# A change to a kernel

A Trainium2 kernel in raw Bass. Each change is traced through the code before it is run; then its result is given, and at the end why.

## The inputs

From the reference program:

~~~python
kernel_name = 'mk_dlrm_tower_d1_rec_r8_3a6094'
~~~

The reference program's inputs, by name, type and shape:

~~~text
r_dense_features: float32 [512, 128]
ids: int32 [512, 26]
tbl_0: float32 [1000, 128]
tbl_1: float32 [125000, 128]
tbl_2: float32 [12500, 128]
tbl_3: float32 [12500, 128]
tbl_4: float32 [1000, 128]
tbl_5: float32 [12500, 128]
tbl_6: float32 [1250, 128]
tbl_7: float32 [1000, 128]
tbl_8: float32 [1000, 128]
tbl_9: float32 [1250, 128]
tbl_10: float32 [1000, 128]
tbl_11: float32 [1250, 128]
tbl_12: float32 [1250, 128]
tbl_13: float32 [12500, 128]
tbl_14: float32 [12500, 128]
tbl_15: float32 [12500, 128]
tbl_16: float32 [1000, 128]
tbl_17: float32 [1250, 128]
tbl_18: float32 [1000, 128]
tbl_19: float32 [1000, 128]
tbl_20: float32 [1250, 128]
tbl_21: float32 [1250, 128]
tbl_22: float32 [1000, 128]
tbl_23: float32 [1250, 128]
tbl_24: float32 [1000, 128]
tbl_25: float32 [1000, 128]
W_top1: float32 [607, 512]
b_top1: float32 [512]
W_top2: float32 [512, 256]
b_top2: float32 [256]
W_top3: float32 [256, 1]
~~~

## The kernel

This version passes the check below.

~~~python
import concourse.bass as bass
from concourse import mybir
from contextlib import ExitStack
B, F, D = 512, 26, 128
P = 128
TILES = B // P
H1, H2 = 512, 256
VOCAB = 1000
MATCHED = [0, 4, 7, 8, 16, 18, 19, 22, 24]
GATHERED = [f for f in range(F) if f not in MATCHED]
NM, NG = len(MATCHED), len(GATHERED)
NV = F + 1
SLOT_VECTORS = [0] + [1 + f for f in MATCHED] + [1 + f for f in GATHERED]
G0 = 1 + NM
SLOTS = 32
ROWS = 8
TP = VOCAB // ROWS
MASKS = 8
CA = 13
NA1, NA2 = NV - 1, NV - 1 - CA
PAIRS1 = CA * NA1
PAIRS = PAIRS1 + (NV - 1 - CA) * NA2
KC = 4
KP = -(-PAIRS // KC)
GJ = 8
GROUPS = [list(range(NG))[i:i + 4] for i in range(0, NG, 4)]
C_BATCHES = [(0, 8), (8, 13), (13, 21), (21, 26)]
def pair_rows():
    out = []
    for c in range(NV - 1):
        for a in range(c + 1, NV):
            n = c * NA1 + a - 1 if c < CA else PAIRS1 + (c - CA) * NA2 + a - CA - 1
            u, v = sorted((SLOT_VECTORS[c], SLOT_VECTORS[a]))
            row = D + v - 1 if u == 0 else D + F + (u - 1) * F - u * (u - 1) // 2 + v - u - 1
            out.append((n // KP, n % KP, row))
    return out
def program(nc, dense, ids, ids_row, tables, w1p, w1, b1, w2, b2, w3, out):
    fp32, f32r, i32 = mybir.dt.float32, mybir.dt.float32r, mybir.dt.int32
    ALU, ACT = mybir.AluOpType, mybir.ActivationFunctionType
    ctx = ExitStack()
    with ctx:
        def sb(name, shape, dt=fp32):
            return ctx.enter_context(nc.sbuf_tensor(name, shape, dt))
        def ps(name, shape):
            return ctx.enter_context(nc.psum_tensor(name, shape, fp32))
        def sem(name):
            return ctx.enter_context(nc.semaphore(name))
        ident = sb("ident", [P, P])
        row_no = sb("row_no", [TP, ROWS])
        idx = sb("idx", [P, TILES, F], i32)
        idsb = sb("idsb", [TP, NM, B], i32)
        raw = sb("raw", [TP, 2, ROWS * D])
        hi = [sb(f"hi{i}", [TP, ROWS * D], f32r) for i in range(2)]
        lo = [sb(f"lo{i}", [TP, ROWS * D], f32r) for i in range(2)]
        mask = [sb(f"mask{i}", [TP, B], f32r) for i in range(MASKS)]
        rows = sb("rows", [P, TILES, NG, D])
        dense_sb = sb("dense_sb", [P, TILES, D])
        embT = sb("embT", [P, B, SLOTS])
        denseT = sb("denseT", [P, TILES, 4, P // 4])
        gram = sb("gram", [P, NV - 1, P // 4])
        pairs = sb("pairs", [P, KC * KP])
        pairsT = sb("pairsT", [KP, KC, P])
        w1_sb = sb("w1_sb", [P, KC, H1])
        w1a = sb("w1a", [P, H1])
        w1b = sb("w1b", [P, H1])
        w1d = sb("w1d", [P, H1])
        w2_sb = sb("w2_sb", [P, H1 // P, H2])
        w3_sb = sb("w3_sb", [P, H2 // P])
        b1_sb = sb("b1_sb", [P, H1 // P])
        b2_sb = sb("b2_sb", [P, H2 // P])
        h1 = sb("h1", [P, H1 // P, P])
        h2 = sb("h2", [P, H2 // P, P])
        y = sb("y", [1, B])
        bank = ps("bank", [P, 2, 512])
        wide = ps("wide", [P, 2, GJ, P])
        h1_ps = ps("h1_ps", [P, H1 // P, P])
        h2_ps = ps("h2_ps", [P, 4, P])
        ids_in = sem("ids_in")
        idsb_in = [sem(f"idsb_in{m}") for m in range(NM)]
        raw_in = [sem("raw_in0"), sem("raw_in1")]
        dense_in = sem("dense_in")
        w1_in = sem("w1_in")
        w_in = sem("w_in")
        rows_in = [[sem(f"rows_in{t}_{g}") for g in range(len(GROUPS))] for t in range(TILES)]
        ident_zero = sem("ident_zero")
        ident_ready = sem("ident_ready")
        row_no_ready = sem("row_no_ready")
        spare_ready = sem("spare_ready")
        w1d_ready = sem("w1d_ready")
        hi_ready = sem("hi_ready")
        lo_ready = sem("lo_ready")
        mask_ready = sem("mask_ready")
        mask_used = sem("mask_used")
        bank_full = sem("bank_full")
        bank_moved = [sem("bank_moved0"), sem("bank_moved1")]
        wide_full = sem("wide_full")
        wide_moved = [sem("wide_moved0"), sem("wide_moved1")]
        h1_full = sem("h1_full")
        h1_moved = sem("h1_moved")
        h2_full = sem("h2_full")
        h2_moved = sem("h2_moved")
        y_full = sem("y_full")
        y_moved = sem("y_moved")
        out_done = sem("out_done")
        steps = [("dense", 0, 0)] + [("match", m, 0) for m in range(NM)]
        back = [[("turn", 0)], [("turn", 1)], [("turn", 2), ("turn", 3)], [("pairsT", 0), ("layer1", 0)],
                [("layer2", 0), ("layer3", 0)]]
        for t in range(TILES):
            for g in range(len(GROUPS)):
                steps.append(("fields", t, g))
                if t:
                    steps += [(kind, t - 1, k) for kind, k in back[g]] if g < len(back) else []
            if t:
                for part in back[len(GROUPS):]:
                    steps += [(kind, t - 1, k) for kind, k in part]
            steps += [("gram", t, k) for k in range(P // 4 // GJ)]
        for part in back:
            steps += [(kind, TILES - 1, k) for kind, k in part]
        BANK = ("dense", "match", "fields", "pairsT")
        WIDE = ("gram", "turn")
        bank_steps = [s for s in steps if s[0] in BANK]
        wide_steps = [s for s in steps if s[0] in WIDE]
        def bank_no(step):
            return bank_steps.index(step)
        def wide_no(step):
            return wide_steps.index(step)
        def wait_bank_moved(eng, n):
            eng.wait_ge(bank_moved[n % 2], n // 2 + 1)
        def wait_wide_moved(eng, n):
            eng.wait_ge(wide_moved[n % 2], 2 * (n // 2 + 1))
        def wait_bank_full(eng, step):
            if step[0] == "match":
                eng.wait_ge(mask_used, ROWS * (step[1] + 1))
            else:
                eng.wait_ge(bank_full, [s for s in bank_steps if s[0] != "match"].index(step) + 1)
        def fields_move(t, g):
            group = GROUPS[g]
            n = bank_no(("fields", t, g)) % 2
            dst = embT[:, t * P:(t + 1) * P, G0 + group[0]:G0 + group[0] + len(group)].rearrange("p b f -> p f b")
            return dst, bank[:, n, 0:len(group) * P].rearrange("p (f b) -> p f b", b=P)
        def gram_moves(t, k):
            n = wide_no(("gram", t, k)) % 2
            out = []
            for s in range(4):
                q = slice(SLOTS * s, SLOTS * (s + 1))
                src = wide[q, n, :, 0:4 * (NV - 1)].rearrange("p j (s c) -> p c j s", s=4)[:, :, :, s]
                out.append((gram[q, :, k * GJ:(k + 1) * GJ], src))
            return out
        def turn_moves(t, k):
            n = wide_no(("turn", t, k)) % 2
            c0, c1 = C_BATCHES[k]
            a0, na, at = (1, NA1, c0 * NA1) if c0 < CA else (CA + 1, NA2, PAIRS1 + (c0 - CA) * NA2)
            out = []
            for s in range(4):
                dst = pairs[32 * s:32 * (s + 1), at:at + (c1 - c0) * na].rearrange("p (c a) -> p c a", a=na)
                out.append((dst, wide[0:32, n, 0:c1 - c0, SLOTS * s + a0:SLOTS * s + NV]))
            return out
        block = ctx.enter_context(nc.Block())
        @block.sync
        def _(sp):
            sp.dma_start(idx[:, :, :], ids.rearrange("(t p) f -> p t f", p=P)).then_inc(ids_in, 16)
            for m, f in enumerate(MATCHED):
                if m >= 2:
                    sp.wait_ge(hi_ready, m - 1)
                    sp.wait_ge(lo_ready, m - 1)
                table = tables[f].rearrange("(p r) d -> p (r d)", r=ROWS)
                full = TP // 16 * 16
                sp.dma_start(raw[0:full, m % 2, :], table[0:full, :]).then_inc(raw_in[m % 2], 16)
                sp.dma_start(raw[full:TP, m % 2, :], table[full:TP, :]).then_inc(raw_in[m % 2], 16)
                if m == 0:
                    sp.dma_start(dense_sb[:, :, :], dense.rearrange("(t p) d -> p t d", p=P)).then_inc(dense_in, 16)
            sp.dma_start(w1_sb[:, :, :], w1p.rearrange("p (k n) -> p k n", k=KC)).then_inc(w_in, 16)
            sp.dma_start(w1a[:, :], w1[0:D, :]).then_inc(w1_in, 16)
            sp.dma_start(w1b[:, :], w1[D + F + F * (F - 1) // 2:, :]).then_inc(w1_in, 16)
            sp.dma_start(w2_sb[:, :, :], w2.rearrange("(k p) n -> p k n", p=P)).then_inc(w_in, 16)
            with nc.allow_non_contiguous_dma(reason="small vectors laid on partitions"):
                sp.dma_start(w3_sb[:, :], w3.rearrange("(k p) o -> p (k o)", p=P)).then_inc(w_in, 16)
                sp.dma_start(b1_sb[:, :], b1.rearrange("(k p) -> p k", p=P)).then_inc(w_in, 16)
                sp.dma_start(b2_sb[:, :], b2.rearrange("(k p) -> p k", p=P)).then_inc(w_in, 16)
            sp.wait_ge(y_moved, TILES)
            sp.dma_start(out.rearrange("b o -> o b"), y[:, :]).then_inc(out_done, 16)
            sp.wait_ge(out_done, 16)
        @block.gpsimd
        def _(pool):
            nc.gpsimd.iota(row_no[:, :], pattern=[[1, ROWS]], base=0, channel_multiplier=ROWS,
                           allow_small_or_imprecise_dtypes=True).then_inc(row_no_ready, 1)
            nc.gpsimd.memset(ident[:, :], 0.0).then_inc(ident_zero, 1)
            pool.wait_ge(ident_zero, 1)
            nc.gpsimd.affine_select(out=ident[:, :], in_=ident[:, :], compare_op=ALU.not_equal, fill=1.0, base=0,
                                    pattern=[[-1, P]], channel_multiplier=1).then_inc(ident_ready, 1)
            pool.wait_ge(ids_in, 16)
            for t in range(TILES):
                for g, group in enumerate(GROUPS):
                    for n in group:
                        f = GATHERED[n]
                        pool.indirect_dma_start(
                            out=rows[:, t, n, :], out_offset=None, in_=tables[f],
                            in_offset=bass.IndirectOffsetOnAxis(ap=idx[:, t, f:f + 1], axis=0),
                        ).then_inc(rows_in[t][g], 16)
        @block.scalar
        def _(act):
            for m, f in enumerate(MATCHED):
                act.dma_start(idsb[:, m, :], ids_row[m:m + 1, :].to_broadcast([TP, B])).then_inc(idsb_in[m], 16)
            def split(m):
                act.wait_ge(raw_in[m % 2], 32 * (m // 2 + 1))
                if m >= 2:
                    act.wait_ge(mask_used, ROWS * (m - 1))
                nc.scalar.activation(hi[m % 2][:, :], raw[:, m % 2, :], ACT.Copy).then_inc(hi_ready, 1)
            def move_bank(step, dst, src):
                n = bank_no(step)
                wait_bank_full(act, step)
                nc.scalar.activation(dst, src, ACT.Copy).then_inc(bank_moved[n % 2], 1)
            def move_wide(step, pieces, share=1):
                n = wide_no(step)
                act.wait_ge(wide_full, n + 1)
                for dst, src in pieces:
                    last = nc.scalar.activation(dst, src, ACT.Copy)
                last.then_inc(wide_moved[n % 2], share)
            split(0)
            for kind, t, k in steps:
                step = (kind, t, k)
                if kind == "dense":
                    src = bank[:, bank_no(step) % 2, :]
                    wait_bank_full(act, step)
                    nc.scalar.activation(denseT[:, :, :, :], src.rearrange("p (t j s) -> p t s j", s=4, t=TILES),
                                         ACT.Copy)
                    move_bank(step, embT[:, :, 0], src)
                elif kind == "match":
                    if t + 1 < NM:
                        split(t + 1)
                    move_bank(step, embT[:, :, 1 + t], bank[:, bank_no(step) % 2, :])
                elif kind == "fields" and bank_no(step) % 2 == 0:
                    dst, src = fields_move(t, k)
                    move_bank(step, dst, src)
                elif kind == "gram":
                    move_wide(step, gram_moves(t, k)[0:2])
                elif kind == "turn" and k % 2 == 0:
                    move_wide(step, turn_moves(t, k), 2)
                elif kind == "layer1":
                    act.wait_ge(h1_full, t + 1)
                    if t == 0:
                        act.wait_ge(w_in, 16 * 5)
                    for o in range(H1 // P):
                        last = nc.scalar.activation(h1[:, o, :], h1_ps[:, o, :], ACT.Relu, bias=b1_sb[:, o:o + 1])
                    last.then_inc(h1_moved, 1)
        @block.vector
        def _(dve):
            def masks(m):
                dve.wait_ge(idsb_in[m], 16)
                for r in range(ROWS):
                    n = m * ROWS + r
                    if n >= MASKS:
                        dve.wait_ge(mask_used, n - MASKS + 1)
                    nc.vector.tensor_scalar(mask[n % MASKS][:, :], idsb[:, m, :], row_no[:, r:r + 1], None,
                                            ALU.is_equal).then_inc(mask_ready, 1)
            def split(m):
                dve.wait_ge(hi_ready, m + 1)
                if m >= 2:
                    dve.wait_ge(mask_used, ROWS * (m - 1))
                nc.vector.tensor_tensor(lo[m % 2][:, :], raw[:, m % 2, :], hi[m % 2][:, :].bitcast(fp32),
                                        ALU.subtract).then_inc(lo_ready, 1)
            def move_bank(step, dst, src):
                n = bank_no(step)
                wait_bank_full(dve, step)
                nc.vector.tensor_copy(dst, src).then_inc(bank_moved[n % 2], 1)
            def move_wide(step, pieces, share=1):
                n = wide_no(step)
                dve.wait_ge(wide_full, n + 1)
                for dst, src in pieces:
                    last = nc.vector.tensor_copy(dst, src)
                last.then_inc(wide_moved[n % 2], share)
            nc.vector.memset(embT[:, :, NV:SLOTS], 0.0).then_inc(spare_ready, 1)
            if KC * KP > PAIRS:
                nc.vector.memset(pairs[:, PAIRS:KC * KP], 0.0).then_inc(spare_ready, 1)
            dve.wait_ge(row_no_ready, 1)
            for kind, t, k in steps:
                step = (kind, t, k)
                if kind == "match":
                    split(t)
                    masks(t)
                elif kind == "fields":
                    if t == 0 and k == 0:
                        dve.wait_ge(w1_in, 32)
                        nc.vector.tensor_tensor(w1d[:, :], w1a[:, :], w1b[:, :], ALU.add).then_inc(w1d_ready, 1)
                    if bank_no(step) % 2 == 1:
                        dst, src = fields_move(t, k)
                        move_bank(step, dst, src)
                elif kind == "gram":
                    move_wide(step, gram_moves(t, k)[2:4])
                elif kind == "turn" and k % 2 == 1:
                    move_wide(step, turn_moves(t, k), 2)
                elif kind == "pairsT":
                    move_bank(step, pairsT[:, :, :],
                              bank[0:KP, bank_no(step) % 2, :].rearrange("p (k b) -> p k b", b=P))
                elif kind == "layer2":
                    dve.wait_ge(h2_full, t + 1)
                    if t == 0:
                        dve.wait_ge(w_in, 16 * 5)
                    for o in range(H2 // P):
                        last = nc.vector.tensor_scalar(h2[:, o, :], h2_ps[:, o, :], b2_sb[:, o:o + 1], 0.0, ALU.add,
                                                       ALU.max)
                    last.then_inc(h2_moved, 1)
                elif kind == "layer3":
                    dve.wait_ge(y_full, t + 1)
                    nc.vector.tensor_copy(y[:, t * P:(t + 1) * P].rearrange("o (j s) -> o s j", s=4),
                                          h2_ps[0:1, 2, :].rearrange("o (s j) -> o s j", s=4)).then_inc(y_moved, 1)
        @block.tensor
        def _(pe):
            def bank_turn(step):
                n = bank_no(step)
                if n >= 2:
                    wait_bank_moved(pe, n - 2)
                return n % 2
            def wide_turn(step):
                n = wide_no(step)
                if n >= 2:
                    wait_wide_moved(pe, n - 2)
                return n % 2
            for kind, t, k in steps:
                step = (kind, t, k)
                if kind == "dense":
                    pe.wait_ge(ident_ready, 1)
                    pe.wait_ge(dense_in, 16)
                    n = bank_turn(step)
                    for i in range(TILES):
                        last = nc.tensor.transpose(bank[:, n, i * P:(i + 1) * P], dense_sb[:, i, :], ident[:, :])
                    last.then_inc(bank_full, 1)
                elif kind == "match":
                    n = bank_turn(step)
                    pe.wait_ge(lo_ready, t + 1)
                    for r in range(ROWS):
                        pe.wait_ge(mask_ready, t * ROWS + r + 1)
                        m = mask[(t * ROWS + r) % MASKS][:, :]
                        nc.tensor.matmul(bank[:, n, :], hi[t % 2][:, r * D:(r + 1) * D], m,
                                         start=(r == 0), stop=False)
                        last = nc.tensor.matmul(bank[:, n, :], lo[t % 2][:, r * D:(r + 1) * D], m,
                                                start=False, stop=(r == ROWS - 1))
                        last.then_inc(mask_used, 1)
                elif kind == "fields":
                    pe.wait_ge(rows_in[t][k], 16 * len(GROUPS[k]))
                    n = bank_turn(step)
                    for i, g in enumerate(GROUPS[k]):
                        last = nc.tensor.transpose(bank[:, n, i * P:(i + 1) * P], rows[:, t, g, :], ident[:, :])
                    last.then_inc(bank_full, 1)
                elif kind == "gram":
                    if k == 0:
                        u = bank_no(("fields", t, len(GROUPS) - 1))
                        wait_bank_moved(pe, u)
                        wait_bank_moved(pe, u - 1)
                        if t == 0:
                            pe.wait_ge(spare_ready, 1)
                    n = wide_turn(step)
                    for j in range(GJ):
                        b = t * P + 4 * (k * GJ + j)
                        last = nc.tensor.matmul(wide[:, n, j, 0:4 * (NV - 1)],
                                                embT[:, b:b + 4, :].rearrange("p s a -> p (s a)"),
                                                embT[:, b:b + 4, 0:NV - 1], start=True, stop=True)
                    last.then_inc(wide_full, 1)
                elif kind == "turn":
                    if k == 0:
                        u = wide_no(("gram", t, P // 4 // GJ - 1))
                        wait_wide_moved(pe, u)
                        wait_wide_moved(pe, u - 1)
                    n = wide_turn(step)
                    c0, c1 = C_BATCHES[k]
                    for c in range(c0, c1):
                        last = nc.tensor.transpose(wide[0:32, n, c - c0, :], gram[:, c, :], ident[:, :])
                    last.then_inc(wide_full, 1)
                elif kind == "pairsT":
                    u = wide_no(("turn", t, len(C_BATCHES) - 1))
                    wait_wide_moved(pe, u)
                    wait_wide_moved(pe, u - 1)
                    if t == 0:
                        pe.wait_ge(spare_ready, 2)
                    n = bank_turn(step)
                    for i in range(KC):
                        last = nc.tensor.transpose(bank[0:KP, n, i * P:(i + 1) * P], pairs[:, i * KP:(i + 1) * KP],
                                                   ident[:, :])
                    last.then_inc(bank_full, 1)
                elif kind == "layer1":
                    wait_bank_moved(pe, bank_no(("pairsT", t, 0)))
                    if t == 0:
                        pe.wait_ge(w_in, 16 * 5)
                        pe.wait_ge(w1d_ready, 1)
                    else:
                        pe.wait_ge(h1_moved, t)
                    x = denseT[:, t, :, :].rearrange("p s j -> p (s j)")
                    for o in range(H1 // P):
                        cols = slice(o * P, (o + 1) * P)
                        nc.tensor.matmul(h1_ps[:, o, :], w1d[:, cols], x, start=True, stop=False)
                        for i in range(KC):
                            last = nc.tensor.matmul(h1_ps[:, o, :], w1_sb[0:KP, i, cols], pairsT[:, i, :],
                                                    start=False, stop=(i == KC - 1))
                    last.then_inc(h1_full, 1)
                elif kind == "layer2":
                    pe.wait_ge(h1_moved, t + 1)
                    if t:
                        pe.wait_ge(y_moved, t)
                    for o in range(H2 // P):
                        for i in range(H1 // P):
                            last = nc.tensor.matmul(h2_ps[:, o, :], w2_sb[:, i, o * P:(o + 1) * P], h1[:, i, :],
                                                    start=(i == 0), stop=(i == H1 // P - 1))
                    last.then_inc(h2_full, 1)
                elif kind == "layer3":
                    pe.wait_ge(h2_moved, t + 1)
                    for i in range(H2 // P):
                        last = nc.tensor.matmul(h2_ps[0:1, 2, :], w3_sb[:, i:i + 1], h2[:, i, :],
                                                start=(i == 0), stop=(i == H2 // P - 1))
                    last.then_inc(y_full, 1)
def kernel(**inputs):
    import numpy as np
    import concourse.bacc as bacc
    from concourse import mybir
    from concourse.bass_utils import run_bass_kernel_spmd as run
    nc = bacc.Bacc("TRN2", target_bir_lowering=False, num_devices=1)
    data = {name: np.ascontiguousarray(a) for name, a in inputs.items()}
    data["ids_row"] = np.ascontiguousarray(data["ids"].T[MATCHED])
    w1p = np.zeros((P, KC, H1), data["W_top1"].dtype)
    chunk, part, row = (list(x) for x in zip(*pair_rows()))
    w1p[part, chunk] = data["W_top1"][row]
    data["w1p"] = w1p.reshape(P, KC * H1)
    arrays, h = {}, {}
    for name, a in data.items():
        arrays[name + "_in"] = a
        h[name] = nc.dram_tensor(name + "_in", a.shape, mybir.dt.from_np(a.dtype), kind="ExternalInput").ap()
    out = nc.dram_tensor("y_out", (B, 1), mybir.dt.float32, kind="ExternalOutput").ap()
    program(nc, h["r_dense_features"], h["ids"], h["ids_row"], [h[f"tbl_{f}"] for f in range(F)], h["w1p"],
            h["W_top1"], h["b_top1"], h["W_top2"], h["b_top2"], h["W_top3"], out)
    r = run(nc, [arrays], core_ids=[0])
    return r.results[0]["y_out"]
~~~

## The check

Each version is built for the chip and then run in the instruction-level simulator with its race detector on. The run must end, and the outputs must be finite and agree with the reference within bounds. A version can fail by a data race, a semaphore race, a deadlock, NaN or inf, wrong values, a read of memory that it has not written, or a refusal by the build. The simulator fills memory that was never written with NaN and refuses most reads of bytes that still belong to an earlier tile.

## Change 1, to the kernel above

~~~diff
--- before.py
+++ after.py
@@ -6,7 +6,7 @@
 TILES = B // P
 H1, H2 = 512, 256
 VOCAB = 1000
-MATCHED = [0, 4, 7, 8, 16, 18, 19, 22, 24]
+MATCHED = [0, 4, 7, 8, 16, 18, 19]
 GATHERED = [f for f in range(F) if f not in MATCHED]
 NM, NG = len(MATCHED), len(GATHERED)
 NV = F + 1
@@ -16,25 +16,28 @@
 ROWS = 8
 TP = VOCAB // ROWS
 MASKS = 8
-CA = 13
-NA1, NA2 = NV - 1, NV - 1 - CA
-PAIRS1 = CA * NA1
-PAIRS = PAIRS1 + (NV - 1 - CA) * NA2
-KC = 4
-KP = -(-PAIRS // KC)
-GJ = 8
+HALF = NV // 2
+MERGED = HALF + 1
+KC = -(-MERGED // 4)
+KX = [len(range(x, MERGED, 4)) for x in range(4)]
+KROWS = [SLOTS * min(4, MERGED - 4 * g) for g in range(KC)]
 GROUPS = [list(range(NG))[i:i + 4] for i in range(0, NG, 4)]
-C_BATCHES = [(0, 8), (8, 13), (13, 21), (21, 26)]
+NJ = P // 4
+BATCHES = [[(j, j + 16) for j in range(0, NJ, 16)]] * (TILES - 1) + [[(j, j + 8) for j in range(0, NJ, 8)]]
+def serves_itself(k, a):
+    return 1 <= a - k <= HALF
 def pair_rows():
     out = []
-    for c in range(NV - 1):
-        for a in range(c + 1, NV):
-            n = c * NA1 + a - 1 if c < CA else PAIRS1 + (c - CA) * NA2 + a - CA - 1
-            u, v = sorted((SLOT_VECTORS[c], SLOT_VECTORS[a]))
-            row = D + v - 1 if u == 0 else D + F + (u - 1) * F - u * (u - 1) // 2 + v - u - 1
-            out.append((n // KP, n % KP, row))
+    for k in range(MERGED):
+        for a in range(NV):
+            c = k if serves_itself(k, a) else k + HALF + 1
+            if c < NV and c != a:
+                u, v = sorted((SLOT_VECTORS[c], SLOT_VECTORS[a]))
+                row = D + v - 1 if u == 0 else D + F + (u - 1) * F - u * (u - 1) // 2 + v - u - 1
+                out.append((k // 4, SLOTS * (k % 4) + a, row))
+    assert len({row for _, _, row in out}) == len(out) == NV * (NV - 1) // 2
     return out
-def program(nc, dense, ids, ids_row, tables, w1p, w1, b1, w2, b2, w3, out):
+def program(nc, dense, ids, ids_row, tables, w1p, w1, own_rows, b1, w2, b2, w3, out):
     fp32, f32r, i32 = mybir.dt.float32, mybir.dt.float32r, mybir.dt.int32
     ALU, ACT = mybir.AluOpType, mybir.ActivationFunctionType
     ctx = ExitStack()
@@ -48,7 +51,7 @@
         ident = sb("ident", [P, P])
         row_no = sb("row_no", [TP, ROWS])
         idx = sb("idx", [P, TILES, F], i32)
-        idsb = sb("idsb", [TP, NM, B], i32)
+        idsb = sb("idsb", [P, NM, B], i32)
         raw = sb("raw", [TP, 2, ROWS * D])
         hi = [sb(f"hi{i}", [TP, ROWS * D], f32r) for i in range(2)]
         lo = [sb(f"lo{i}", [TP, ROWS * D], f32r) for i in range(2)]
@@ -57,9 +60,8 @@
         dense_sb = sb("dense_sb", [P, TILES, D])
         embT = sb("embT", [P, B, SLOTS])
         denseT = sb("denseT", [P, TILES, 4, P // 4])
-        gram = sb("gram", [P, NV - 1, P // 4])
-        pairs = sb("pairs", [P, KC * KP])
-        pairsT = sb("pairsT", [KP, KC, P])
+        own = sb("own", [P, KC], i32)
+        pairsT = [sb(f"pairsT{i}", [P, KC, 4, NJ]) for i in range(2)]
         w1_sb = sb("w1_sb", [P, KC, H1])
         w1a = sb("w1a", [P, H1])
         w1b = sb("w1b", [P, H1])
@@ -72,11 +74,10 @@
         h2 = sb("h2", [P, H2 // P, P])
         y = sb("y", [1, B])
         bank = ps("bank", [P, 2, 512])
-        wide = ps("wide", [P, 2, GJ, P])
-        h1_ps = ps("h1_ps", [P, H1 // P, P])
-        h2_ps = ps("h2_ps", [P, 4, P])
+        wide = ps("wide", [P, 16, P])
+        acc = [ps(f"acc{i}", [P, 4, P]) for i in range(2)]
         ids_in = sem("ids_in")
-        idsb_in = [sem(f"idsb_in{m}") for m in range(NM)]
+        idsb_in = [sem("idsb_in0"), sem("idsb_in1")]
         raw_in = [sem("raw_in0"), sem("raw_in1")]
         dense_in = sem("dense_in")
         w1_in = sem("w1_in")
@@ -94,40 +95,40 @@
         bank_full = sem("bank_full")
         bank_moved = [sem("bank_moved0"), sem("bank_moved1")]
         wide_full = sem("wide_full")
-        wide_moved = [sem("wide_moved0"), sem("wide_moved1")]
+        base_copied = sem("base_copied")
+        wide_moved = sem("wide_moved")
         h1_full = sem("h1_full")
-        h1_moved = sem("h1_moved")
+        h1_moved = [sem("h1_moved0"), sem("h1_moved1")]
         h2_full = sem("h2_full")
-        h2_moved = sem("h2_moved")
+        h2_moved = [sem("h2_moved0"), sem("h2_moved1")]
         y_full = sem("y_full")
         y_moved = sem("y_moved")
         out_done = sem("out_done")
         steps = [("dense", 0, 0)] + [("match", m, 0) for m in range(NM)]
-        back = [[("turn", 0)], [("turn", 1)], [("turn", 2), ("turn", 3)], [("pairsT", 0), ("layer1", 0)],
-                [("layer2", 0), ("layer3", 0)]]
+        LG, LT = len(GROUPS), TILES - 1
+        between = {}
+        for t in range(1, LT):
+            between["gram", t, 0] = [("layer1", t - 1, 0)]
+            between["gram", t, 1] = [("layer2", t - 1, 0)]
+            between["fields", t + 1, 0] = [("layer3", t - 1, 0)]
+        between["gram", 0, 0] = [("fields", 1, g) for g in range(3)]
+        between["fields", LT, 0].append(("layer1", LT - 1, 0))
+        between["fields", LT, 1] = [("layer2", LT - 1, 0)]
+        between["fields", LT, 2] = [("layer3", LT - 1, 0)]
         for t in range(TILES):
-            for g in range(len(GROUPS)):
-                steps.append(("fields", t, g))
-                if t:
-                    steps += [(kind, t - 1, k) for kind, k in back[g]] if g < len(back) else []
-            if t:
-                for part in back[len(GROUPS):]:
-                    steps += [(kind, t - 1, k) for kind, k in part]
-            steps += [("gram", t, k) for k in range(P // 4 // GJ)]
-        for part in back:
-            steps += [(kind, TILES - 1, k) for kind, k in part]
-        BANK = ("dense", "match", "fields", "pairsT")
-        WIDE = ("gram", "turn")
+            for step in [("fields", t, g) for g in range(LG)] + [("gram", t, n) for n in range(len(BATCHES[t]))]:
+                steps += [] if step in steps else [step]
+                steps += between.get(step, [])
+        steps += [("layer1", LT, 0), ("layer2", LT, 0), ("layer3", LT, 0)]
+        BANK = ("dense", "match", "fields")
         bank_steps = [s for s in steps if s[0] in BANK]
-        wide_steps = [s for s in steps if s[0] in WIDE]
+        wide_steps = [s for s in steps if s[0] == "gram"]
         def bank_no(step):
             return bank_steps.index(step)
         def wide_no(step):
             return wide_steps.index(step)
         def wait_bank_moved(eng, n):
             eng.wait_ge(bank_moved[n % 2], n // 2 + 1)
-        def wait_wide_moved(eng, n):
-            eng.wait_ge(wide_moved[n % 2], 2 * (n // 2 + 1))
         def wait_bank_full(eng, step):
             if step[0] == "match":
                 eng.wait_ge(mask_used, ROWS * (step[1] + 1))
@@ -138,23 +139,13 @@
             n = bank_no(("fields", t, g)) % 2
             dst = embT[:, t * P:(t + 1) * P, G0 + group[0]:G0 + group[0] + len(group)].rearrange("p b f -> p f b")
             return dst, bank[:, n, 0:len(group) * P].rearrange("p (f b) -> p f b", b=P)
-        def gram_moves(t, k):
-            n = wide_no(("gram", t, k)) % 2
-            out = []
-            for s in range(4):
-                q = slice(SLOTS * s, SLOTS * (s + 1))
-                src = wide[q, n, :, 0:4 * (NV - 1)].rearrange("p j (s c) -> p c j s", s=4)[:, :, :, s]
-                out.append((gram[q, :, k * GJ:(k + 1) * GJ], src))
-            return out
-        def turn_moves(t, k):
-            n = wide_no(("turn", t, k)) % 2
-            c0, c1 = C_BATCHES[k]
-            a0, na, at = (1, NA1, c0 * NA1) if c0 < CA else (CA + 1, NA2, PAIRS1 + (c0 - CA) * NA2)
-            out = []
-            for s in range(4):
-                dst = pairs[32 * s:32 * (s + 1), at:at + (c1 - c0) * na].rearrange("p (c a) -> p c a", a=na)
-                out.append((dst, wide[0:32, n, 0:c1 - c0, SLOTS * s + a0:SLOTS * s + NV]))
-            return out
+        def merged(t, n, s, x, first):
+            j0, j1 = BATCHES[t][n]
+            at = j0 % 16
+            dst = pairsT[t % 2][SLOTS * x:SLOTS * (x + 1), 0:KX[x], s, j0:j1]
+            c = NV * s + first + x
+            src = wide[SLOTS * s:SLOTS * (s + 1), at:at + j1 - j0, c:c + 4 * KX[x] - 3:4].rearrange("p j g -> p g j")
+            return dst, src
         block = ctx.enter_context(nc.Block())
         @block.sync
         def _(sp):
@@ -174,6 +165,7 @@
             sp.dma_start(w1b[:, :], w1[D + F + F * (F - 1) // 2:, :]).then_inc(w1_in, 16)
             sp.dma_start(w2_sb[:, :, :], w2.rearrange("(k p) n -> p k n", p=P)).then_inc(w_in, 16)
             with nc.allow_non_contiguous_dma(reason="small vectors laid on partitions"):
+                sp.dma_start(own[:, :], own_rows).then_inc(w_in, 16)
                 sp.dma_start(w3_sb[:, :], w3.rearrange("(k p) o -> p (k o)", p=P)).then_inc(w_in, 16)
                 sp.dma_start(b1_sb[:, :], b1.rearrange("(k p) -> p k", p=P)).then_inc(w_in, 16)
                 sp.dma_start(b2_sb[:, :], b2.rearrange("(k p) -> p k", p=P)).then_inc(w_in, 16)
@@ -199,8 +191,9 @@
                         ).then_inc(rows_in[t][g], 16)
         @block.scalar
         def _(act):
-            for m, f in enumerate(MATCHED):
-                act.dma_start(idsb[:, m, :], ids_row[m:m + 1, :].to_broadcast([TP, B])).then_inc(idsb_in[m], 16)
+            act.dma_start(idsb[:, 0, :], ids_row[0:1, :].to_broadcast([P, B])).then_inc(idsb_in[0], 16)
+            act.dma_start(idsb[:, 1:NM, :], ids_row[1:NM, :].rearrange("(o m) b -> o (m b)", o=1)
+                          .to_broadcast([P, (NM - 1) * B])).then_inc(idsb_in[1], 16)
             def split(m):
                 act.wait_ge(raw_in[m % 2], 32 * (m // 2 + 1))
                 if m >= 2:
@@ -210,12 +203,6 @@
                 n = bank_no(step)
                 wait_bank_full(act, step)
                 nc.scalar.activation(dst, src, ACT.Copy).then_inc(bank_moved[n % 2], 1)
-            def move_wide(step, pieces, share=1):
-                n = wide_no(step)
-                act.wait_ge(wide_full, n + 1)
-                for dst, src in pieces:
-                    last = nc.scalar.activation(dst, src, ACT.Copy)
-                last.then_inc(wide_moved[n % 2], share)
             split(0)
             for kind, t, k in steps:
                 step = (kind, t, k)
@@ -233,25 +220,32 @@
                     dst, src = fields_move(t, k)
                     move_bank(step, dst, src)
                 elif kind == "gram":
-                    move_wide(step, gram_moves(t, k)[0:2])
-                elif kind == "turn" and k % 2 == 0:
-                    move_wide(step, turn_moves(t, k), 2)
+                    act.wait_ge(wide_full, wide_no(step) + 1)
+                    for s in range(4):
+                        for x in range(4):
+                            dst, src = merged(t, k, s, x, HALF + 1)
+                            last = nc.scalar.activation(dst, src, ACT.Copy)
+                        last.then_inc(base_copied, 1)
                 elif kind == "layer1":
-                    act.wait_ge(h1_full, t + 1)
+                    act.wait_ge(h1_full, 2 * t + 1)
                     if t == 0:
-                        act.wait_ge(w_in, 16 * 5)
-                    for o in range(H1 // P):
-                        last = nc.scalar.activation(h1[:, o, :], h1_ps[:, o, :], ACT.Relu, bias=b1_sb[:, o:o + 1])
-                    last.then_inc(h1_moved, 1)
+                        act.wait_ge(w_in, 16 * 6)
+                    for o in range(2):
+                        last = nc.scalar.activation(h1[:, o, :], acc[0][:, o, :], ACT.Relu, bias=b1_sb[:, o:o + 1])
+                    last.then_inc(h1_moved[0], 1)
+                elif kind == "layer2":
+                    act.wait_ge(h2_full, 2 * t + 1)
+                    nc.scalar.activation(h2[:, 0, :], acc[0][:, 2, :], ACT.Relu,
+                                         bias=b2_sb[:, 0:1]).then_inc(h2_moved[0], 1)
         @block.vector
         def _(dve):
             def masks(m):
-                dve.wait_ge(idsb_in[m], 16)
+                dve.wait_ge(idsb_in[min(m, 1)], 16)
                 for r in range(ROWS):
                     n = m * ROWS + r
                     if n >= MASKS:
                         dve.wait_ge(mask_used, n - MASKS + 1)
-                    nc.vector.tensor_scalar(mask[n % MASKS][:, :], idsb[:, m, :], row_no[:, r:r + 1], None,
+                    nc.vector.tensor_scalar(mask[n % MASKS][:, :], idsb[0:TP, m, :], row_no[:, r:r + 1], None,
                                             ALU.is_equal).then_inc(mask_ready, 1)
             def split(m):
                 dve.wait_ge(hi_ready, m + 1)
@@ -263,15 +257,8 @@
                 n = bank_no(step)
                 wait_bank_full(dve, step)
                 nc.vector.tensor_copy(dst, src).then_inc(bank_moved[n % 2], 1)
-            def move_wide(step, pieces, share=1):
-                n = wide_no(step)
-                dve.wait_ge(wide_full, n + 1)
-                for dst, src in pieces:
-                    last = nc.vector.tensor_copy(dst, src)
-                last.then_inc(wide_moved[n % 2], share)
             nc.vector.memset(embT[:, :, NV:SLOTS], 0.0).then_inc(spare_ready, 1)
-            if KC * KP > PAIRS:
-                nc.vector.memset(pairs[:, PAIRS:KC * KP], 0.0).then_inc(spare_ready, 1)
+            nc.vector.memset(wide[:, :, 4 * NV:4 * NV + 1], 0.0).then_inc(spare_ready, 1)
             dve.wait_ge(row_no_ready, 1)
             for kind, t, k in steps:
                 step = (kind, t, k)
@@ -286,35 +273,35 @@
                         dst, src = fields_move(t, k)
                         move_bank(step, dst, src)
                 elif kind == "gram":
-                    move_wide(step, gram_moves(t, k)[2:4])
-                elif kind == "turn" and k % 2 == 1:
-                    move_wide(step, turn_moves(t, k), 2)
-                elif kind == "pairsT":
-                    move_bank(step, pairsT[:, :, :],
-                              bank[0:KP, bank_no(step) % 2, :].rearrange("p (k b) -> p k b", b=P))
+                    if wide_no(step) == 0:
+                        dve.wait_ge(w_in, 16 * 6)
+                    for s in range(4):
+                        dve.wait_ge(base_copied, 4 * wide_no(step) + s + 1)
+                        for x in range(4):
+                            dst, src = merged(t, k, s, x, 0)
+                            part = own[SLOTS * x:SLOTS * (x + 1), 0:KX[x]]
+                            last = nc.vector.copy_predicated(dst, part[:, :, None].to_broadcast(dst.shape), src)
+                    last.then_inc(wide_moved, 1)
+                elif kind == "layer1":
+                    dve.wait_ge(h1_full, 2 * t + 2)
+                    for o in range(2):
+                        last = nc.vector.tensor_scalar(h1[:, 2 + o, :], acc[1][:, o, :], b1_sb[:, 2 + o:3 + o], 0.0,
+                                                       ALU.add, ALU.max)
+                    last.then_inc(h1_moved[1], 1)
                 elif kind == "layer2":
-                    dve.wait_ge(h2_full, t + 1)
-                    if t == 0:
-                        dve.wait_ge(w_in, 16 * 5)
-                    for o in range(H2 // P):
-                        last = nc.vector.tensor_scalar(h2[:, o, :], h2_ps[:, o, :], b2_sb[:, o:o + 1], 0.0, ALU.add,
-                                                       ALU.max)
-                    last.then_inc(h2_moved, 1)
+                    dve.wait_ge(h2_full, 2 * t + 2)
+                    nc.vector.tensor_scalar(h2[:, 1, :], acc[1][:, 2, :], b2_sb[:, 1:2], 0.0, ALU.add,
+                                            ALU.max).then_inc(h2_moved[1], 1)
                 elif kind == "layer3":
                     dve.wait_ge(y_full, t + 1)
                     nc.vector.tensor_copy(y[:, t * P:(t + 1) * P].rearrange("o (j s) -> o s j", s=4),
-                                          h2_ps[0:1, 2, :].rearrange("o (s j) -> o s j", s=4)).then_inc(y_moved, 1)
+                                          acc[0][0:1, 3, :].rearrange("o (s j) -> o s j", s=4)).then_inc(y_moved, 1)
         @block.tensor
         def _(pe):
             def bank_turn(step):
                 n = bank_no(step)
                 if n >= 2:
                     wait_bank_moved(pe, n - 2)
-                return n % 2
-            def wide_turn(step):
-                n = wide_no(step)
-                if n >= 2:
-                    wait_wide_moved(pe, n - 2)
                 return n % 2
             for kind, t, k in steps:
                 step = (kind, t, k)
@@ -347,64 +334,53 @@
                         u = bank_no(("fields", t, len(GROUPS) - 1))
                         wait_bank_moved(pe, u)
                         wait_bank_moved(pe, u - 1)
-                        if t == 0:
-                            pe.wait_ge(spare_ready, 1)
-                    n = wide_turn(step)
-                    for j in range(GJ):
-                        b = t * P + 4 * (k * GJ + j)
-                        last = nc.tensor.matmul(wide[:, n, j, 0:4 * (NV - 1)],
+                    n = wide_no(step)
+                    j0, j1 = BATCHES[t][k]
+                    before = [m for m, (_, u, v) in enumerate(wide_steps[:n])
+                              if BATCHES[u][v][0] % 16 < j0 % 16 + j1 - j0 and
+                              j0 % 16 < BATCHES[u][v][0] % 16 + BATCHES[u][v][1] - BATCHES[u][v][0]]
+                    if before:
+                        pe.wait_ge(wide_moved, before[-1] + 1)
+                    else:
+                        pe.wait_ge(spare_ready, 2)
+                    for j in range(j0, j1):
+                        b = t * P + 4 * j
+                        last = nc.tensor.matmul(wide[:, j % 16, 0:4 * NV],
                                                 embT[:, b:b + 4, :].rearrange("p s a -> p (s a)"),
-                                                embT[:, b:b + 4, 0:NV - 1], start=True, stop=True)
+                                                embT[:, b:b + 4, 0:NV], start=True, stop=True)
                     last.then_inc(wide_full, 1)
-                elif kind == "turn":
-                    if k == 0:
-                        u = wide_no(("gram", t, P // 4 // GJ - 1))
-                        wait_wide_moved(pe, u)
-                        wait_wide_moved(pe, u - 1)
-                    n = wide_turn(step)
-                    c0, c1 = C_BATCHES[k]
-                    for c in range(c0, c1):
-                        last = nc.tensor.transpose(wide[0:32, n, c - c0, :], gram[:, c, :], ident[:, :])
-                    last.then_inc(wide_full, 1)
-                elif kind == "pairsT":
-                    u = wide_no(("turn", t, len(C_BATCHES) - 1))
-                    wait_wide_moved(pe, u)
-                    wait_wide_moved(pe, u - 1)
+                elif kind == "layer1":
+                    pe.wait_ge(wide_moved, wide_no(("gram", t, len(BATCHES[t]) - 1)) + 1)
                     if t == 0:
-                        pe.wait_ge(spare_ready, 2)
-                    n = bank_turn(step)
-                    for i in range(KC):
-                        last = nc.tensor.transpose(bank[0:KP, n, i * P:(i + 1) * P], pairs[:, i * KP:(i + 1) * KP],
-                                                   ident[:, :])
-                    last.then_inc(bank_full, 1)
-                elif kind == "layer1":
-                    wait_bank_moved(pe, bank_no(("pairsT", t, 0)))
-                    if t == 0:
-                        pe.wait_ge(w_in, 16 * 5)
+                        pe.wait_ge(w_in, 16 * 6)
                         pe.wait_ge(w1d_ready, 1)
                     else:
-                        pe.wait_ge(h1_moved, t)
+                        pe.wait_ge(y_moved, t)
                     x = denseT[:, t, :, :].rearrange("p s j -> p (s j)")
                     for o in range(H1 // P):
                         cols = slice(o * P, (o + 1) * P)
-                        nc.tensor.matmul(h1_ps[:, o, :], w1d[:, cols], x, start=True, stop=False)
-                        for i in range(KC):
-                            last = nc.tensor.matmul(h1_ps[:, o, :], w1_sb[0:KP, i, cols], pairsT[:, i, :],
-                                                    start=False, stop=(i == KC - 1))
-                    last.then_inc(h1_full, 1)
+                        dst = acc[o // 2][:, o % 2, :]
+                        nc.tensor.matmul(dst, w1d[:, cols], x, start=True, stop=False)
+                        for g in range(KC):
+                            last = nc.tensor.matmul(dst, w1_sb[0:KROWS[g], g, cols],
+                                                    pairsT[t % 2][0:KROWS[g], g, :, :].rearrange("p s j -> p (s j)"),
+                                                    start=False, stop=(g == KC - 1))
+                        if o % 2:
+                            last.then_inc(h1_full, 1)
                 elif kind == "layer2":
-                    pe.wait_ge(h1_moved, t + 1)
-                    if t:
-                        pe.wait_ge(y_moved, t)
-                    for o in range(H2 // P):
-                        for i in range(H1 // P):
-                            last = nc.tensor.matmul(h2_ps[:, o, :], w2_sb[:, i, o * P:(o + 1) * P], h1[:, i, :],
-                                                    start=(i == 0), stop=(i == H1 // P - 1))
-                    last.then_inc(h2_full, 1)
+                    for half in range(2):
+                        pe.wait_ge(h1_moved[half], t + 1)
+                        for o in range(H2 // P):
+                            for i in (2 * half, 2 * half + 1):
+                                last = nc.tensor.matmul(acc[o][:, 2, :], w2_sb[:, i, o * P:(o + 1) * P], h1[:, i, :],
+                                                        start=(i == 0), stop=(i == H1 // P - 1))
+                            if half:
+                                last.then_inc(h2_full, 1)
                 elif kind == "layer3":
-                    pe.wait_ge(h2_moved, t + 1)
                     for i in range(H2 // P):
-                        last = nc.tensor.matmul(h2_ps[0:1, 2, :], w3_sb[:, i:i + 1], h2[:, i, :],
+                        pe.wait_ge(h2_moved[i], t + 1)
+                    for i in range(H2 // P):
+                        last = nc.tensor.matmul(acc[0][0:1, 3, :], w3_sb[:, i:i + 1], h2[:, i, :],
                                                 start=(i == 0), stop=(i == H2 // P - 1))
                     last.then_inc(y_full, 1)
 def kernel(**inputs):
@@ -418,6 +394,8 @@
     w1p = np.zeros((P, KC, H1), data["W_top1"].dtype)
     chunk, part, row = (list(x) for x in zip(*pair_rows()))
     w1p[part, chunk] = data["W_top1"][row]
+    data["own_rows"] = np.array([[serves_itself(4 * g + p // SLOTS, p % SLOTS) for g in range(KC)]
+                                 for p in range(P)], np.int32)
     data["w1p"] = w1p.reshape(P, KC * H1)
     arrays, h = {}, {}
     for name, a in data.items():
@@ -425,6 +403,6 @@
         h[name] = nc.dram_tensor(name + "_in", a.shape, mybir.dt.from_np(a.dtype), kind="ExternalInput").ap()
     out = nc.dram_tensor("y_out", (B, 1), mybir.dt.float32, kind="ExternalOutput").ap()
     program(nc, h["r_dense_features"], h["ids"], h["ids_row"], [h[f"tbl_{f}"] for f in range(F)], h["w1p"],
-            h["W_top1"], h["b_top1"], h["W_top2"], h["b_top2"], h["W_top3"], out)
+            h["W_top1"], h["own_rows"], h["b_top1"], h["W_top2"], h["b_top2"], h["W_top3"], out)
     r = run(nc, [arrays], core_ids=[0])
     return r.results[0]["y_out"]
~~~

### Trace

1. Hunks in order.
 - Constants: MATCHED goes from 9 to 7. HALF=13, MERGED=14, KX=[4,4,3,3], KROWS=[128,128,128,64] and BATCHES are new, KC stays 4, and `pair_rows` is rewritten.
 - Buffers: `idsb` gets 128 partitions. `own` and two `pairsT` are new, while `gram` and `pairs` go. PSUM becomes `bank`, `wide [P,16,P]`, `acc[0]`, `acc[1]`.
 - Semaphores: two `idsb_in`, `base_copied`, a single `wide_moved`, and paired `h1_moved` and `h2_moved`.
 - Order: `between` replaces `back`, and "turn" and "pairsT" go.
 - `merged` replaces the move helpers. SP also loads `own`. ACT loads the ids in two DMAs.
 - ACT and DVE share gram moves, layer1 and layer2. PE has new waits and destinations.
 - The host adds `own_rows`.

2. PSUM space: `bank` takes 2 banks, `wide` is 16*128*4 = 8 KiB or 4 banks, and each `acc` takes 1. The sum is 8 of 8 banks, so it fits, and each `acc` fills exactly one bank.

3. Is every pair weighted once? Row k holds c=k where 1<=a-k<=13, else c=k+14. Pairs at distance at most 13 whose lower member is at most 13 come from the first form. Lower members from 14 up, and distances of 14 or more, come from the second. That gives 351 distinct rows, so the assert holds. `own_rows` uses k=4g+p//32 and a=p%32, matching `(k // 4, SLOTS * (k % 4) + a, row)`.

4. Columns of `wide`: `c = NV * s + first + x`. For s=3, first=14, x=1 the columns are 96,100,104,108. The matmul writes 0:108, so column 108 rests on `memset(wide[:, :, 4 * NV:4 * NV + 1], 0.0)`. `start=True` clears bits and not data, as the Trainium skill's PSUM page says. PE waits `spare_ready` 2 before the first batch. For s<3 the overrun column belongs to the next sample; it is finite and meets a zero weight. Rows a=27..31 come from the zeroed `embT` slots.

5. Is `pairsT` written wherever layer1 reads it? x=0,1 write g=0..3; x=2,3 write g=0..2. Layer1 reads 64 partitions for g=3, which are x=0,1. Complete.

6. `copy_predicated`: dst is [32,KX,nj], the mask is `part[:, :, None]` broadcast to that shape, and src is [32,KX,nj]. Only one tensor comes from PSUM; mask and dst start on the same quadrant 32x. `own` is loaded under `w_in`: six increments (w1, w2, own, w3, b1, b2) match `16 * 6`.

7. The id DMA has dst [128,6,512] and source [128,3072], with equal element counts. Whether the builder asks for equal shapes is not settled by the printed lines. The consumer waits `idsb_in[min(m, 1)]` at 16, with one DMA on each semaphore, and reads `idsb[0:TP, m, :]`, which is written.

8. Step order by hand: fields 0 (0..4), gram 0,0, fields 1 (0..2), gram 0,1, fields 1 (3,4), gram 1,0, layer1 0, gram 1,1, layer2 0, fields 2,0, layer3 0, and so on. Late: fields 3,0, layer3 1, layer1 2, fields 3,1, layer2 2, fields 3,2, layer3 2, fields 3,3 and 3,4, gram 3,0..3, layer1 3, layer2 3, layer3 3. Fields have bank numbers 8+5t+g, so the order stays monotone. ACT, DVE and PE walk the same list, and in the entries listed here PE's waits on ACT and DVE name earlier entries, which leaves no cycle among them.

9. Reuse of `wide`: gram 0,1 overlaps 0,0 and waits `wide_moved` 1. Gram 3,0 and 3,1 both wait 6, 3,2 waits 7 and 3,3 waits 8. Each half is two whole banks. DVE increments only after `base_copied` for s=3, so ACT has finished too. Within a batch DVE reads quadrant s while ACT reads later quadrants, and the PSUM page finds different quadrants clean.

10. Reuse of `pairsT[t%2]`: gram 2,0 rewrites buffer 0 after `wide_full`, which PE raises after layer1 0. Matmuls complete in program order, so this is ordered. Gram 3,0 against layer1 1 is the same.

11. `acc` in layer1: o=0,1 go to `acc[0]` and raise `h1_full` to 2t+1; o=2,3 go to `acc[1]` and raise it to 2t+2. ACT reads `acc[0]` while PE writes the other bank. DVE waits 2t+2, then reads `acc[1][:, 0:2, :]` and raises `h1_moved[1]`.

12. Layer2, half 0: does PE enter `acc[1]` before DVE has left it? The wait is `pe.wait_ge(h1_moved[half], t + 1)` with half=0, which is ACT's semaphore. The loop then runs `for o in range(H2 // P)`, so o=1 writes `acc[1][:, 2, :]` with i=0,1. `h1_moved[1]` is awaited only at half=1. Thus DVE's reads of columns 0..255 of that bank and PE's writes of columns 256..383 share a bank and all four quadrants.

13. Does another wait order them? At t=0 the step between is gram 1,1, waiting `wide_moved` 3, which DVE raises in gram 1,0, ahead of its layer1. At t=2 only fields 3,1 intervenes. Its number is 24, and it waits `bank_moved` for 22, moved by ACT. At t=3 layer2 follows layer1 directly. Nothing orders the pair.

14. Can they meet in time at t=3? ACT starts on `acc[0]` while PE does ten matmuls into `acc[1]`, so `h1_moved[0]` is probably up when those end. DVE then starts two PSUM reads of 128 columns. PE does only two matmuls into `acc[0]` before its first into `acc[1]`. Overlap is quite likely. The PSUM page says TensorE writing and VectorE reading one bank and quadrant at once raise `PSUM_COLLISION`, disjoint columns included.

15. The rest: layer3 waits both `h2_moved` before writing `acc[0]`. Layer1 t waits `y_moved` t, covering DVE's read of `acc[0]`. In half 1, ACT reads `acc[0]` only after its o=0 matmuls, while PE is in `acc[1]`. The halves' accumulation groups sit in separate banks, with no other start in between.

16. Weighing: arithmetic, coverage and slot reuse close. The open fault is the bank conflict in `acc[1]` between DVE's layer1 read and PE's first-half layer2 matmul, unordered for every t. The id DMA's shapes are a smaller doubt. The forecast is a data race of the bank kind; a pass remains possible if only overlapping bytes are compared.

Verdict before the run: it fails with a data race (chance of passing: 27 in 100).

### Result

The version failed with a data race.

~~~text
PsumBankConflict: PSUM bank conflict (core 0): PE WRITE(acc1) and the earlier DVE READ(acc1) both use PSUM bank 7, partitions 0-31, and nothing orders them: the earlier instruction is DVE instruction #121 and engine PE is only synchronized with DVE instructions through #119.
Prior Instruction I-788 : DVE TensorScalarPtr out=[dt.float32@h1_set+384:[[512, 128], [1, 128]]] in=[dt.float32@acc1_set+128:[[512, 128], [1, 128]], dt.float32@b1_sb_set+3:[[4, 128], [1, 1]], 0] op0=AluOpType.add reverse0=False op1=AluOpType.max reverse1=False apply_transpose=False is_tensor_scalar_addr=False is_scalar_tensor_tensor=False is_tensor_tensor_scan=False negate_second_output=False  update:S[h1_moved1]++1
Current Instruction I-1309 :  PE Matmult out=[dt.float32@acc1_set+256:[[512, 128], [1, 128]]] in=[dt.float32@h1_set:[[512, 128], [1, 128]], dt.float32@w2_sb_set+128:[[1024, 128], [1, 128]]] start_tensor_calc=True stop_tensor_calc=False tile_size=(128, 128) tile_position=(0, 0) 
~~~

## Trying a fix

Step 12 found it; step 13's t=0 case fits. DVE #121 is the second layer1 read, `acc1_set+128`; #119 ends gram 1,0, all that `wide_moved` 3 covers. PE's write at `acc1_set+256` needs `h1_moved[1]` before o=1 in half 0.

~~~diff
--- before.py
+++ after.py
@@ -370,6 +370,6 @@
                 elif kind == "layer2":
                     for half in range(2):
-                        pe.wait_ge(h1_moved[half], t + 1)
                         for o in range(H2 // P):
+                            pe.wait_ge(h1_moved[max(half, o)], t + 1)
                             for i in (2 * half, 2 * half + 1):
                                 last = nc.tensor.matmul(acc[o][:, 2, :], w2_sb[:, i, o * P:(o + 1) * P], h1[:, i, :],
~~~

PE now waits for ACT before entering `acc[0]` and for DVE before entering `acc[1]`; half 1 still waits for DVE's part of `h1`. No count changes. DVE needs only `h1_full` 2t+2, raised before layer2, so no cycle arises. Layer3 and the next layer1 already wait for the other readers of both banks. The remaining risk is a fault later than t=0's layer2, in the batches of eight or in the values. Chance of passing: 90 in 100.

The patched version passed the check.

The pass confirms that the missing DVE wait was the fault, and no later one showed; the patched version was not run on a chip. The patch cures it. It gives up the overlap of DVE's layer1 reads with the two half-0 matmuls into `acc[1]`, which is the conflict itself. The early start on `acc[0]` remains, and the waits repeated in half 1 add no order.

## Why change 1 failed

The Trainium skill's PSUM page makes the unit to guard bank × quadrant, whichever columns are touched. In the earlier kernel layer1 and layer2 wrote separate `h1_ps` and `h2_ps`, and ACT, the one reader of `h1_ps`, raised the one `h1_moved` that preceded layer2.

A chip would be harmed whenever the two accesses overlap: that page measured `PSUM_COLLISION` and mostly wrong read data, disjoint columns included. No chip run is shown.

The trace in hindsight. Step 12 decided it, with step 13 excluding other orderings. Recounting holds: batches of 16 fill all of `wide`, so gram 1,1 does wait for `wide_moved` 3; fields 3,1 is bank number 24 and waits on 22, moved by ACT. The column ranges, 0..255 against 256..383, are right too.

The doubt in step 7 over the id DMA's shapes is settled: the failing version was built and ran in the simulator, and the patched version keeps that DMA and passed. Step 14's timing is an estimate; the checker reports missing order and does not need the overlap. Step 16's hope that overlapping bytes alone might be compared did not hold.

To carry over. When work of two engines comes to share a PSUM bank and a quadrant of it, check that a wait orders their accesses, even where the columns are disjoint. Where one semaphore is split per engine, check that the first TensorE write to the shared bank follows the wait for the engine that reads it.
